# A change to a kernel

A Trainium2 kernel in raw Bass. Each change is traced through the code before it is run; then its result is given, and at the end why.

## The inputs

From the reference program:

~~~python
kernel_name = 'mk_xattn_seq_d2_seqx_r2_f949a3'
~~~

The reference program's inputs, by name, type and shape:

~~~text
x: float32 [8, 100, 640]
ctx_2048: float32 [8, 722, 1024]
fside_S_0: float32 [100]
L0_xattn_Wq: float32 [640, 640]
L0_xattn_Wk: float32 [640, 1024]
L0_xattn_Wv: float32 [640, 1024]
L0_xattn_Wk_ip: float32 [640, 1024]
L0_xattn_Wv_ip: float32 [640, 1024]
L0_xattn_Wo: float32 [640, 640]
L0_xattn_bo: float32 [640]
L1_xattn_Wq: float32 [640, 640]
L1_xattn_Wk: float32 [1024, 640]
L1_xattn_Wv: float32 [1024, 640]
L1_xattn_Wk_ip: float32 [1024, 640]
L1_xattn_Wv_ip: float32 [1024, 640]
L1_xattn_Wout: float32 [640, 640]
L1_xattn_bout: float32 [640]
~~~

## The kernel

This version passes the check below. Parts that the changes do not touch are left out, as marked.

~~~python
from contextlib import ExitStack
import concourse.bass as bass
import numpy as np
from concourse import mybir
ALU = mybir.AluOpType
ACT = mybir.ActivationFunctionType
AX = mybir.AxisListType
F32 = mybir.dt.float32
F32R = mybir.dt.float32r
F16 = mybir.dt.float16
BF16 = mybir.dt.bfloat16
I32 = mybir.dt.int32
RMAX = bass.bass_isa.ReduceOp.max
P = 128
B, S, C, CC = 8, 100, 640, 1024
TOK = 722
H, D = 20, 32
TEXT = 77
IP = TOK - TEXT
LAYERS = 2
HG = P // D
G = H // HG
KT = CC // P
CT = C // P
KEY = 108
NIP = -(-IP // KEY)
NT = 1 + NIP
TP = TEXT + 1
IPP = KEY * NIP
HALF = IPP // 2
LAST = IP - KEY * (NIP - 1)
TOKP = TP + IPP
Q4 = HG * S
VS = 3 * D + 2
PW = Q4 + 32
MT = B * S // 2
STEPS = B * G
SC = float(D) ** -0.5
SEM = 0.5
TINY = 1e-30
TOP = 2.0 ** 14
EXP_BITS = 0x7F800000
LOWEST = -3.0e38
def xattn_pair_kernel(nc, ctx_d, x_d, w_d, wq_d, wo_d, bias_d, mask_d, const_d, x1_d, out_d):
    with ExitStack() as stack:
        def sb(name, shape, dt):
            return stack.enter_context(nc.sbuf_tensor(name, shape, dt))
        def psum(name, shape, dt=F32):
            return stack.enter_context(nc.psum_tensor(name, shape, dt))
        def sem(name):
            return stack.enter_context(nc.semaphore(name))
# ... lines 52 to 71 left out
        k_hi = sb("k_hi", [P, 2, IPP], F32R)
        k_lo = sb("k_lo", [P, 2, IPP], F32R)
        kt32 = sb("kt32", [P, G, TP], F32)
        kt_hi = sb("kt_hi", [P, G, TP], F32R)
# ... lines 76 to 78 left out
        q_hi = sb("q_hi", [P, HG, S], F32R)
        q_lo = sb("q_lo", [P, HG, S], F32R)
        shift = sb("shift", [P, HG, S], F32R)
        sel = sb("sel", [P, 2, KEY], F32R)
# ... lines 83 to 89 left out
        mx = sb("mx", [S, P], F32)
        semq = sb("semq", [S, 2, HALF], F32)
        semk = sb("semk", [KEY, NIP, S], F32)
        ti = sb("ti", [P, 2, HALF], F32)
# ... lines 94 to 101 left out
        inv = sb("inv", [P, 4], F32)
        sm = sb("sm", [S, 4], F32)
        primer = sb("primer", [1, 16], F32)
        bankA, bankB = psum("bankA", [P, 512]), psum("bankB", [P, 512])
        rows = psum("rows", [P, 2, 512])
        st = psum("st", [P, 2, 512])
        pv = psum("pv", [P, 2, 512])
        banks = (bankA, bankB)
# ... lines 110 to 112 left out
        ctx_in, ctx_chain, ctx_high, ctx_low = sem("ctx_in"), sem("ctx_chain"), sem("ctx_high"), sem("ctx_low")
# ... lines 114 to 116 left out
        row_full, row_free = sem("row_full"), sem("row_free")
        kt_high, kt_low = sem("kt_high"), sem("kt_low")
        k_full, k_high, k_low = sem("k_full"), sem("k_high"), sem("k_low")
        v_full, vT_ok, vt_full = sem("v_full"), sem("vT_ok"), sem("vt_full")
        v_high, v_res, v_mid, v_parts = sem("v_high"), sem("v_res"), sem("v_mid"), sem("v_parts")
        qrow_ok, qbd_ok, q_high, q_low = sem("qrow_ok"), sem("qbd_ok"), sem("q_high"), sem("q_low")
        s_full, sadd, p_high, p_low = sem("s_full"), sem("sadd"), sem("p_high"), sem("p_low")
        pv_full, pv_read, norm, o_sum = sem("pv_full"), sem("pv_read"), sem("norm"), sem("o_sum")
        probs, pads, inv_ok = sem("probs"), sem("pads"), sem("inv_ok")
        PRIMED = (s_full, pv_full, p_high, p_low, row_free, vt_full, v_res, v_parts, q_low, pv_read, qrow_ok)
        def after(eng, s, n):
            eng.wait_ge(s, n + 1 if s in PRIMED else n)
        def row_uses(l, last):
            names = [(n, 0) for n in ("logit", "ti", "pT", "semq", "semk")] if l else []
            for g in range(G):
                names += [(n, g) for n in ("max0", "max1", "max2", "max3", "shift")]
                if g:
                    names.append(("oT", g - 1))
                if g == G - 2 and not (l and last):
                    names.append(("cmax", g))
            return names + ([] if last else [("kt", 0)]) + [("oT", G - 1)]
        USES = [1 + (B - 1) * len(row_uses(l, False)) + len(row_uses(l, True)) for l in range(LAYERS)]
        def is_last(i):
            return isinstance(i, int) and i == B - 1
        def row_use(l, i, name, g=0):
            if name == "kt" and isinstance(i, int):
                return sum(USES[:l])
            return i * len(row_uses(l, False)) + (sum(USES[:l]) + 1 + row_uses(l, is_last(i)).index((name, g)))
        def step(l, i, g):
            return i * G + (l * STEPS + g)
# ... lines 147 to 189 left out
        def _(pe):
# ... lines 191 to 216 left out
                    if half:
                        pe.wait_ge(q_evac, CT)
                linear(wq, lambda k: xh[:, k, :], 2 * l + half, q_evac)
            def pairs(out, hi_lo_w, hi_lo_x, n_k, each_k=None):
                for k in range(n_k):
                    if each_k:
                        each_k(k)
                    for m, (a, b) in enumerate(((0, 0), (0, 1), (1, 0))):
                        mm = nc.tensor.matmul(out, hi_lo_w[a](k), hi_lo_x[b](k), start=(k == 0 and m == 0),
                                              stop=(k == n_k - 1 and m == 2))
                return mm
            def weights(w, g):
                return [lambda k, t=t: t[:, w, k, g * P:(g + 1) * P] for t in (w_hi, w_lo)]
            def tokens(a, b):
                return [lambda k, t=t: t[:, k, a:b] for t in (c_hi, c_lo)]
            def k_text(l, i):
                after(pe, row_free, row_use(l, i, "kt"))
                for g in range(G):
                    mm = pairs(rows[:, 0, g * TP:(g + 1) * TP], weights(0, g), tokens(0, TP), KT)
                mm.then_inc(row_full, 1)
            def k_unit(l, i, g, c):
                u = step(l, i, g)
                after(pe, v_res, 2 * u)
                each = (lambda k: pe.wait_ge(ctx_low, i * KT + (KT * (l * B + 1) + k + 1))) if g == G and c == 0 else None
                pairs(banks[c][:, 0:HALF], weights(1, g % G), tokens(TP + c * HALF, TP + (c + 1) * HALF),
                      KT, each).then_inc(k_full, 1)
            def v_unit(l, i, g, c):
                u = step(l, i, g)
                pe.wait_ge(k_low, 2 * u + (c + 1))
                if c == 0:
                    pairs(bankA[:, 0:TP], weights(2, g % G), tokens(0, TP), KT)
                    mm = pairs(bankA[:, TP:TP + HALF], weights(3, g % G), tokens(TP, TP + HALF), KT)
                else:
                    mm = pairs(bankB[:, 0:HALF], weights(3, g % G), tokens(TP + HALF, TOKP), KT)
                mm.then_inc(v_full, 1)
            def v_turn(l, i, g, c):
                u = step(l, i, g)
                pe.wait_ge(vT_ok, 2 * u + (c + 1))
                for n, t in enumerate(range(4) if c == 0 else range(4, NT)):
                    a = TP + (t - 1) * KEY if t else 0
                    mm = nc.tensor.transpose(banks[c][0:KEY, n * P:(n + 1) * P], vT[:, a:a + KEY], ident)
                mm.then_inc(vt_full, 1)
            def max_scores(l, i, g, h):
                t = step(l, i, g)
                if h == 0:
                    pe.wait_ge(q_high, t + 1)
                    pe.wait_ge(k_high, 2 * t + 2)
                    pe.wait_ge(kt_high, i + (l * B + 1))
                after(pe, row_free, row_use(l, i, f"max{h}", g))
                nc.tensor.matmul(rows[0:S, 0, 0:HALF], q_hi[:, h, :], k_hi[:, g % 2, 0:HALF], start=True, stop=True)
                nc.tensor.matmul(rows[0:S, 0, HALF:HALF + TP], q_hi[:, h, :], kt_hi[:, g, :], start=True, stop=True)
                nc.tensor.matmul(rows[0:S, 1, 0:HALF], q_hi[:, h, :], k_hi[:, g % 2, HALF:IPP],
                                 start=True, stop=True).then_inc(row_full, 1)
            def max_turn(l, i, g):
                after(pe, row_free, row_use(l, i, "shift", g))
                nc.tensor.transpose(rows[:, 0, 0:S], mx[:], ident[0:S, 0:S]).then_inc(row_full, 1)
            def context_turn(l, i):
                pe.wait_ge(ctx_chain, i * 6 + (6 * (l * B + 1) + 1))
                after(pe, row_free, row_use(l, i, "cmax", G - 2))
                nc.tensor.transpose(rows[:, 0, 0:P], cs[:, 0:1].to_broadcast([P, P]), ident).then_inc(row_full, 1)
            def score_tile(l, i, g, j):
                t = step(l, i, g)
                if j == 0:
                    after(pe, q_low, t + 1)
                    pe.wait_ge(k_low, 2 * t + 2)
                    pe.wait_ge(kt_low, i + (l * B + 1))
                after(pe, p_high, t * NT + max(j - 1, 0))
                n = KEY if j else TP
                out = st[0:n, j % 2, 0:Q4]
                hi = k_hi[:, g % 2, (j - 1) * KEY:j * KEY] if j else kt_hi[:, g, :]
                lo = k_lo[:, g % 2, (j - 1) * KEY:j * KEY] if j else kt_lo[:, g, :]
                nc.tensor.matmul(out, hi, q_hi[:, :, :], start=True, stop=False)
                nc.tensor.matmul(out, hi, q_lo[:, :, :], start=False, stop=False)
                nc.tensor.matmul(out, lo, q_hi[:, :, :], start=False, stop=False)
                if j == 0:
                    after(pe, row_free, row_use(l, i, "shift", g) + 1)
                nc.tensor.matmul(out, sel[:, min(j, 1), 0:n], shift[:, :, :], start=False, stop=True).then_inc(s_full, 1)
            def weigh(l, i, g, half):
                t = step(l, i, g)
                if half == 0:
# ... lines 297 to 307 left out
                if half:
                    mm.then_inc(pv_full, 1)
            def o_turn(l, i, g):
                pe.wait_ge(o_sum, step(l, i, g) + 1)
                after(pe, row_free, row_use(l, i, "oT", g))
                nc.tensor.transpose(rows[:, 0, 0:S], acc[:, 0].rearrange("s h d -> s (h d)"),
                                    ident[0:S, 0:S]).then_inc(row_full, 1)
            def project(l, i, g):
                return (lambda: k_unit(l, i, g, 0), lambda: k_unit(l, i, g, 1), lambda: v_unit(l, i, g, 0),
                        lambda: v_unit(l, i, g, 1), lambda: v_turn(l, i, g, 0), lambda: v_turn(l, i, g, 1))
            def nothing():
                return (lambda: None,) * 6
            def semantic(l, i, k0):
                after(pe, qrow_ok, i + (l * B + 1))
                after(pe, row_free, row_use(l, i, "logit"))
                for g in range(G):
                    mm = nc.tensor.matmul(rows[0:S, 0, 0:TP], q_row[:, g, :], kt32[:, g, :],
                                          start=(g == 0), stop=(g == G - 1))
                mm.then_inc(row_full, 1)
                after(pe, row_free, row_use(l, i, "ti"))
                for c in range(2):
                    mm = pairs(rows[0:TP, c, 0:HALF], tokens(0, TP), tokens(TP + c * HALF, TP + (c + 1) * HALF), KT)
                mm.then_inc(row_full, 1)
                pe.wait_ge(probs, i * 5 + 5)
                after(pe, row_free, row_use(l, i, "pT"))
                nc.tensor.transpose(rows[:, 0, 0:S], mx[:], ident[0:S, 0:S]).then_inc(row_full, 1)
                after(pe, row_free, row_use(l, i, "semq"))
                for c in range(2):
                    mm = nc.tensor.matmul(rows[0:S, c, 0:HALF], pT[:], ti[0:TEXT, c, :], start=True, stop=True)
                mm.then_inc(row_full, 1)
                k0()
                after(pe, row_free, row_use(l, i, "semk"))
                tif = ti[0:TEXT].rearrange("p c t -> p (c t)")
                for j in range(NIP):
                    mm = nc.tensor.matmul(rows[0:KEY, j // 3, j % 3 * S:(j % 3 + 1) * S],
                                          tif[:, j * KEY:(j + 1) * KEY], pT[:], start=True, stop=True)
                mm.then_inc(row_full, 1)
            def row(l, i):
                for g in range(G):
                    new_row = g == G - 1 and not is_last(i)
                    units = project(l, i, g + 1) if g < G - 1 or new_row else nothing()
                    k0, k1, v0, v1, t0, t1 = nothing() if g == G - 1 else units
                    if l and g == 0:
                        semantic(l, i, k0)
                    else:
                        k0()
                    max_scores(l, i, g, 0)
                    if g:
                        weigh(l, i, g - 1, 0)
                    max_scores(l, i, g, 1)
                    if g:
                        weigh(l, i, g - 1, 1)
                    max_scores(l, i, g, 2)
                    k1()
                    max_scores(l, i, g, 3)
                    v0()
                    max_turn(l, i, g)
                    score_tile(l, i, g, 0)
                    if g:
                        o_turn(l, i, g - 1)
                    score_tile(l, i, g, 1)
                    if g == G - 2 and not (l and is_last(i)):
                        context_turn(l, i)
                    v1()
                    score_tile(l, i, g, 2)
                    score_tile(l, i, g, 3)
                    t0()
                    if new_row:
                        units[0]()
                    score_tile(l, i, g, 4)
                    score_tile(l, i, g, 5)
                    t1()
                    if new_row:
                        units[1]()
                    score_tile(l, i, g, 6)
                if new_row:
                    k_text(l, i)
                weigh(l, i, G - 1, 0), weigh(l, i, G - 1, 1)
                for unit in (units[2:4] if new_row else ()):
                    unit()
                o_turn(l, i, G - 1)
                for unit in (units[4:] if new_row else ()):
                    unit()
            pe.wait_ge(const_in, 64)
            for half in range(2):
                q_half(0, half)
            for l in range(LAYERS):
                pe.wait_ge(w_low, 8 * (l + 1))
                pe.wait_ge(q_evac, 2 * CT * (l + 1))
                pe.wait_ge(sel_ok, 2)
                pe.wait_ge(pads, l + 1)
                first = project(l, -1, G)
                first[0](), first[1]()
                k_text(l, -1)
                for unit in first[2:]:
                    unit()
                with pe.Fori(0, B - 1) as i:
                    row(l, i)
                row(l, B - 1)
# ... lines 407 to 409 left out
        def _(act):
# ... lines 411 to 422 left out
            def split_context(k):
                nc.scalar.activation(c_hi[:, k, :], ctx_raw[:, k, :], ACT.Copy, scale=cs[:, 4:5]).then_inc(ctx_high, 1)
# ... lines 425 to 430 left out
            def k_text(l, i):
                act.wait_ge(row_full, row_use(l, i, "kt") + 1)
                after(act, s_full, i * G * NT + (l * STEPS + G) * NT)
                nc.scalar.activation(kt32[:].rearrange("p g t -> p (g t)"), rows[:, 0, 0:G * TP], ACT.Copy,
                                     scale=inv[:, 0:1]).then_inc(row_free, 1)
                after(act, row_free, row_use(l, i, "kt") + 1)
                nc.scalar.activation(kt_hi[:], kt32[:], ACT.Copy).then_inc(kt_high, 1)
            def k_unit(l, i, g, c):
                u = step(l, i, g)
                act.wait_ge(k_full, 2 * u + (c + 1))
                if g == G and c == 0:
                    act.wait_ge(inv_ok, i + (l * B + 2))
                after(act, s_full, (u if g == G else u - 1) * NT)
                nc.scalar.activation(k_hi[:, g % G % 2, c * HALF:(c + 1) * HALF], banks[c][:, 0:HALF], ACT.Copy,
                                     scale=inv[:, 1:2]).then_inc(k_high, 1)
            def v_unit(l, i, g, c):
                u = step(l, i, g)
                act.wait_ge(v_full, 2 * u + (c + 1))
                after(act, vt_full, 2 * u)
                if c == 0:
                    nc.scalar.activation(vT[:, 0:TP], bankA[:, 0:TP], ACT.Copy, scale=inv[:, 2:3])
                    last = nc.scalar.activation(vT[:, TP:TP + HALF], bankA[:, TP:TP + HALF], ACT.Copy, scale=inv[:, 3:4])
                else:
                    last = nc.scalar.activation(vT[:, TP + HALF:TOKP], bankB[:, 0:HALF], ACT.Copy, scale=inv[:, 3:4])
                last.then_inc(vT_ok, 1)
            def v_turn(l, i, g, c):
                u = step(l, i, g)
                after(act, vt_full, 2 * u + (c + 1))
                after(act, pv_full, u if g == G else u - 1)
                a, b = (0, 4) if c == 0 else (4, NT)
                nc.scalar.activation(vst[0:KEY, g % G % 2, a:b, :, 0:D].rearrange("p t h d -> p (t h) d"),
                                     banks[c][0:KEY, 0:(b - a) * P].rearrange("p (n d) -> p n d", d=D),
                                     ACT.Copy).then_inc(v_high, 1)
# ... lines 464 to 482 left out
            def o_turn(l, i, g):
                act.wait_ge(row_full, row_use(l, i, "oT", g) + 1)
                nc.scalar.activation(qo[:, g, bass.ds(i * S, S)], rows[:, 0, 0:S], ACT.Copy).then_inc(row_free, 1)
            def project(l, i, g):
                return (lambda: k_unit(l, i, g, 0), lambda: k_unit(l, i, g, 1), lambda: v_unit(l, i, g, 0),
                        lambda: v_unit(l, i, g, 1), lambda: v_turn(l, i, g, 0), lambda: v_turn(l, i, g, 1))
            def nothing():
                return (lambda: None,) * 6
            def new_units(l, i):
                k0, k1, v0, v1, t0, t1 = project(l, i, G)
                k0(), k1()
                k_text(l, i)
                v0(), v1()
                if not isinstance(i, int):
                    o_turn(l, i, G - 1)
                t0(), t1()
            def row(l, i):
                if l:
                    act.wait_ge(row_full, row_use(l, i, "logit") + 1)
                    act.wait_ge(probs, i * 5 + 2)
                    nc.scalar.activation(mx[:, 0:TEXT], rows[0:S, 0, 0:TEXT], ACT.Exp, bias=sm[:, 1:2],
                                         scale=SC).then_inc(row_free, 1)
                for g in range(G):
                    k0, k1, v0, v1, t0, t1 = project(l, i, g + 1) if g < G - 1 else nothing()
                    new_context = g == G - 1 and not (l and is_last(i))
                    q_high_part(l, i, g)
                    k0()
                    if new_context:
                        act.wait_ge(ctx_chain, i * 6 + 6 * (l * B + 2))
                        for k in range(KT):
                            split_context(k)
                    k1()
                    v0()
                    exps(l, i, g, 0)
                    if g:
                        o_turn(l, i, g - 1)
                    exps(l, i, g, 1)
                    v1()
                    exps(l, i, g, 2)
                    exps(l, i, g, 3)
                    t0()
                    exps(l, i, g, 4)
                    exps(l, i, g, 5)
                    t1()
                    exps(l, i, g, 6)
                if is_last(i):
                    o_turn(l, i, G - 1)
                else:
                    new_units(l, i)
            load_weight(0, 0)
            act.wait_ge(ctx_chain, 6)
            for k in range(KT):
                split_context(k)
# ... lines 536 to 580 left out
            def v_turn(l, i, g, c):
                u = step(l, i, g)
                after(pool, v_res, 2 * u + (c + 1))
                a, b = (0, 4) if c == 0 else (4, NT)
                n = (b - a) * HG
                rest = v_rest[0:KEY, 0:n * D].rearrange("p (n d) -> p n d", d=D)
                one = ones[0:KEY, 0:1].unsqueeze(2).to_broadcast([KEY, n, D])
                mid, low = (vst[0:KEY, g % G % 2, a:b, :, m * D:(m + 1) * D].rearrange("p t h d -> p (t h) d")
                            for m in (1, 2))
                nc.gpsimd.tensor_tensor(mid, rest, one, ALU.mult).then_inc(v_mid, 1)
                pool.wait_ge(v_mid, 2 * u + (c + 1))
                nc.gpsimd.tensor_tensor(low, rest, mid, ALU.subtract).then_inc(v_parts, 1)
# ... lines 593 to 595 left out
            def row(l, i):
                for g in range(1, G):
                    q_spread(l, i, g)
                    v_turn(l, i, g, 0), v_turn(l, i, g, 1)
                if not is_last(i):
                    new_units(l, i)
# ... lines 602 to 618 left out
        def _(dve):
# ... lines 620 to 640 left out
            def context_part(n, k):
                if k == 0:
                    dve.wait_ge(ctx_in, n * 16 + 16)
                nc.vector.tensor_reduce(cparts[:, k:k + 1], ctx_raw[:, k, :], AX.X, ALU.max,
                                        apply_absolute_value=True).then_inc(ctx_parts, 1)
            def context_max(n):
                dve.wait_ge(ctx_parts, n * KT + KT)
                nc.vector.tensor_reduce(cs[:, 0:1], cparts[:], AX.X, ALU.max).then_inc(ctx_chain, 1)
            def context_turn(l, i):
                dve.wait_ge(row_full, row_use(l, i, "cmax", G - 2) + 1)
                nc.vector.tensor_reduce(cs[:, 1:2], rows[:, 0, 0:P], AX.X, ALU.max).then_inc(ctx_chain, 1)
                dve.wait_ge(ctx_chain, i * 6 + (6 * (l * B + 1) + 2))
                nc.vector.tensor_copy(cs[:, 6:7], cs[:, 1:2]).then_inc(row_free, 1)
            def context_scale(n):
                scale_chain(cs, ctx_chain, n * 6, cs[:, 4:5], cs[:, 5:6])
            def split_context(n, k):
                dve.wait_ge(ctx_high, n * KT + (k + 1))
                nc.vector.scalar_tensor_tensor(c_lo[:, k, :], ctx_raw[:, k, :], cs[:, 4:5], c_hi[:, k, :],
                                               ALU.mult, ALU.subtract).then_inc(ctx_low, 1)
# ... lines 660 to 666 left out
            def k_text(l, i):
                dve.wait_ge(kt_high, i + (l * B + 2))
                nc.vector.tensor_tensor(kt_lo[:], kt32[:], kt_hi[:].bitcast(F32), ALU.subtract).then_inc(kt_low, 1)
            def k_unit(l, i, g, c):
                u = step(l, i, g)
                dve.wait_ge(k_high, 2 * u + (c + 1))
                a, b = c * HALF, (c + 1) * HALF
                nc.vector.scalar_tensor_tensor(k_lo[:, g % G % 2, a:b], banks[c][:, 0:HALF], inv[:, 1:2],
                                               k_hi[:, g % G % 2, a:b].bitcast(F32), ALU.mult, ALU.subtract).then_inc(k_low, 1)
            def v_turn(l, i, g, c):
                u = step(l, i, g)
                dve.wait_ge(v_high, 2 * u + (c + 1))
                after(dve, v_parts, 2 * u + c)
                a, b = (0, 4) if c == 0 else (4, NT)
                n = b - a
                nc.vector.tensor_tensor(v_rest[0:KEY, 0:n * P].rearrange("p (n d) -> p n d", d=D),
                                        banks[c][0:KEY, 0:n * P].rearrange("p (n d) -> p n d", d=D),
                                        vst[0:KEY, g % G % 2, a:b, :, 0:D].rearrange("p t h d -> p (t h) d"),
                                        ALU.subtract).then_inc(v_res, 1)
            def q_low_part(l, i, g):
                dve.wait_ge(q_high, step(l, i, g) + 1)
                nc.vector.tensor_tensor(q_lo[:], qbd[:], q_hi[:].bitcast(F32), ALU.subtract).then_inc(q_low, 1)
            def maxima(l, i, g, h):
                dve.wait_ge(row_full, row_use(l, i, f"max{h}", g) + 1)
                nc.vector.tensor_reduce(mx[:, h:h + 1], rows[0:S, 0, HALF:HALF + TP], AX.X, ALU.max)
                if l:
                    last = nc.vector.tensor_tensor_reduce(out=ti[0:S], in0=rows[0:S, :, 0:HALF], in1=semq[:], scale=1.0,
                                                          scalar=LOWEST, op0=ALU.add, op1=ALU.max,
                                                          accum_out=mx[:, HG + h:HG + h + 1])
                else:
                    last = nc.vector.tensor_reduce(mx[:, HG + h:HG + h + 1], rows[0:S, :, 0:HALF], AX.XY, ALU.max)
                last.then_inc(row_free, 1)
            def shift_build(l, i, g):
                dve.wait_ge(row_full, row_use(l, i, "shift", g) + 1)
                after(dve, s_full, step(l, i, g) * NT)
                nc.vector.tensor_tensor(shift[:], rows[:, 0, 0:S].unsqueeze(1).to_broadcast([P, HG, S]),
                                        nmask.unsqueeze(2).to_broadcast([P, HG, S]), ALU.mult).then_inc(row_free, 1)
            def add_semantic(l, i, g, j):
                t = step(l, i, g)
# ... lines 706 to 733 left out
            def project(l, i, g):
                return (lambda: k_unit(l, i, g, 0), lambda: k_unit(l, i, g, 1), lambda: v_turn(l, i, g, 0),
                        lambda: v_turn(l, i, g, 1))
            def new_scale(l, i):
                if l or not isinstance(i, int):
                    dve.wait_ge(vT_ok, 2 * step(l, i, G))
                dve.wait_ge(ctx_chain, i * 6 + 6 * (l * B + 2))
                nc.vector.tensor_scalar(inv[:], winv[:], cs[:, 5:6], None, ALU.mult).then_inc(inv_ok, 1)
            def new_units(l, i):
                k0, k1, t0, t1 = project(l, i, G)
                k0(), k1()
                k_text(l, i)
                if not isinstance(i, int):
                    normalise(l, i, G - 1)
                t0(), t1()
            def semantic(l, i):
                dve.wait_ge(row_full, row_use(l, i, "logit") + 1)
                nc.vector.tensor_reduce(sm[:, 0:1], rows[0:S, 0, 0:TEXT], AX.X, ALU.max).then_inc(probs, 1)
                dve.wait_ge(probs, i * 5 + 1)
                nc.vector.tensor_scalar(sm[:, 1:2], sm[:, 0:1], -SC, None, ALU.mult).then_inc(probs, 1)
                q_low_part(l, i, 0)
                after(dve, row_free, row_use(l, i, "logit") + 1)
                nc.vector.tensor_reduce(sm[:, 2:3], mx[:, 0:TEXT], AX.X, ALU.add).then_inc(probs, 1)
                dve.wait_ge(probs, i * 5 + 3)
                nc.vector.reciprocal(sm[:, 3:4], sm[:, 2:3]).then_inc(probs, 1)
                dve.wait_ge(probs, i * 5 + 4)
                nc.vector.tensor_scalar(mx[:, 0:TEXT], mx[:, 0:TEXT], sm[:, 3:4], None, ALU.mult).then_inc(probs, 1)
                dve.wait_ge(row_full, row_use(l, i, "ti") + 1)
                nc.vector.tensor_scalar(ti[0:TP], rows[0:TP, :, 0:HALF], cs[0:TP, 5:6], cs[0:TP, 5:6],
                                        ALU.mult, ALU.mult).then_inc(row_free, 1)
                dve.wait_ge(row_full, row_use(l, i, "pT") + 1)
                nc.vector.tensor_copy(pT[:], rows[0:TEXT, 0, 0:S]).then_inc(row_free, 1)
                dve.wait_ge(row_full, row_use(l, i, "semq") + 1)
                nc.vector.tensor_scalar(semq[:], rows[0:S, :, 0:HALF], SEM, None, ALU.mult).then_inc(row_free, 1)
                dve.wait_ge(row_full, row_use(l, i, "semk") + 1)
                nc.vector.tensor_scalar(semk[:].rearrange("p (b t) q -> p b (t q)", b=2),
                                        rows[0:KEY, :, 0:NIP // 2 * S], SEM, None, ALU.mult).then_inc(row_free, 1)
            def row(l, i):
                for g in range(G):
                    k0, k1, t0, t1 = project(l, i, g + 1) if g < G - 1 else (lambda: None,) * 4
                    new_context = not (l and is_last(i))
                    splits = iter(range(KT)) if g == G - 1 and new_context else iter(())
                    def split(count):
                        for _, k in zip(range(count), splits):
                            split_context(i + (l * B + 1), k)
                    if l and g == 0:
                        semantic(l, i)
                    else:
                        q_low_part(l, i, g)
                    k0()
                    if g == G - 1 and not is_last(i):
                        new_scale(l, i)
                    maxima(l, i, g, 0)
                    split(1)
                    maxima(l, i, g, 1)
                    split(1)
                    maxima(l, i, g, 2)
                    if g:
                        normalise(l, i, g - 1)
                    maxima(l, i, g, 3)
                    k1()
                    shift_build(l, i, g)
                    split(1)
                    for j in range(NT):
                        if l and j < NT - 1:
                            add_semantic(l, i, g, j + 1)
                        prob_low(l, i, g, j)
                        if g == G - 2 and j == 1 and new_context:
                            context_turn(l, i)
                            context_scale(i + (l * B + 1))
                        if j == 3:
                            t0()
                        if j == 5:
                            t1()
                        if j < 2:
                            split(2 + j)
                        if g == 2 and new_context:
                            context_part(i + (l * B + 1), j)
                    if g == 2 and new_context:
                        context_part(i + (l * B + 1), NT)
                        context_max(i + (l * B + 1))
                if is_last(i):
# ... lines 816 to 818 left out
            dve.wait_ge(const_in, 64)
            nc.vector.tensor_copy(sel[:].rearrange("p a k -> p (a k)"), sel_raw).then_inc(sel_ok, 1)
            nc.vector.memset(mx[:], 0.0).then_inc(sel_ok, 1)
            for k in range(KT):
# ... lines 823 to 842 left out
def kernel(x, ctx_2048, fside_S_0, L0_xattn_Wq, L0_xattn_Wk, L0_xattn_Wv, L0_xattn_Wk_ip, L0_xattn_Wv_ip,
# ... lines 844 to 855 left out
    weights = [np.asarray(w).T for w in (L0_xattn_Wk, L0_xattn_Wk_ip, L0_xattn_Wv, L0_xattn_Wv_ip)]
# ... lines 857 to 877 left out
    ins = [nc.dram_tensor(n, a.shape, mybir.dt.from_np(a.dtype), kind="ExternalInput").ap() for n, a in arrays.items()]
    x1 = nc.dram_tensor("x1_dram", (2, P, CT, MT), F32, kind="Internal").ap()
    out = nc.dram_tensor("out_dram", (2, P, CT, MT), F32, kind="ExternalOutput").ap()
# ... lines 881 to 884 left out
~~~

## The check

Each version is built for the chip and then run in the instruction-level simulator with its race detector on. The run must end, and the outputs must be finite and agree with the reference within bounds. A version can fail by a data race, a semaphore race, a deadlock, NaN or inf, wrong values, a read of memory that it has not written, or a refusal by the build. The simulator fills memory that was never written with NaN and refuses most reads of bytes that still belong to an earlier tile. The race detector takes semaphore waits and drains, with what follows from them, as order. Queue order serves between TensorE's matmuls and transposes, except in the row-tile case below; on another engine it does not order a compute instruction's write after an earlier compute instruction's read, whatever the distance. It also counts as data races, when nothing orders them, two engines on one PSUM bank and 32-partition quadrant, reads included; two matmuls from different row tiles of one tiling mode into one bank and quadrant; and two Pool instructions in which different Q7 cores both read or both write the same 16 partitions, the cores being counted from each operand's start partition. A wait on an engine's compute instruction covers its earlier compute instructions. Most reads of SBUF or PSUM bytes last written under another tensor's name are refused, padding included.

## Change 1, to the kernel above

~~~diff
--- before.py
+++ after.py
@@ -35,6 +35,7 @@
 PW = Q4 + 32
 MT = B * S // 2
 STEPS = B * G
+EARLY = 2
 SC = float(D) ** -0.5
 SEM = 0.5
 TINY = 1e-30
@@ -102,7 +103,8 @@
         inv = sb("inv", [P, 4], F32)
         sm = sb("sm", [S, 4], F32)
         primer = sb("primer", [1, 16], F32)
-        bankA, bankB = psum("bankA", [P, 512]), psum("bankB", [P, 512])
+        proj = psum("proj", [P, 2, 512])
+        bankA, bankB = proj[:, 0, :], proj[:, 1, :]
         rows = psum("rows", [P, 2, 512])
         st = psum("st", [P, 2, 512])
         pv = psum("pv", [P, 2, 512])
@@ -132,7 +134,7 @@
                 names += [(n, g) for n in ("max0", "max1", "max2", "max3", "shift")]
                 if g:
                     names.append(("oT", g - 1))
-                if g == G - 2 and not (l and last):
+                if g == G - 3 and not (l and last):
                     names.append(("cmax", g))
             return names + ([] if last else [("kt", 0)]) + [("oT", G - 1)]
         USES = [1 + (B - 1) * len(row_uses(l, False)) + len(row_uses(l, True)) for l in range(LAYERS)]
@@ -217,13 +219,13 @@
                     if half:
                         pe.wait_ge(q_evac, CT)
                 linear(wq, lambda k: xh[:, k, :], 2 * l + half, q_evac)
-            def pairs(out, hi_lo_w, hi_lo_x, n_k, each_k=None):
-                for k in range(n_k):
+            def pairs(out, hi_lo_w, hi_lo_x, ks=range(KT), each_k=None):
+                for k in ks:
                     if each_k:
                         each_k(k)
                     for m, (a, b) in enumerate(((0, 0), (0, 1), (1, 0))):
                         mm = nc.tensor.matmul(out, hi_lo_w[a](k), hi_lo_x[b](k), start=(k == 0 and m == 0),
-                                              stop=(k == n_k - 1 and m == 2))
+                                              stop=(k == KT - 1 and m == 2))
                 return mm
             def weights(w, g):
                 return [lambda k, t=t: t[:, w, k, g * P:(g + 1) * P] for t in (w_hi, w_lo)]
@@ -232,23 +234,30 @@
             def k_text(l, i):
                 after(pe, row_free, row_use(l, i, "kt"))
                 for g in range(G):
-                    mm = pairs(rows[:, 0, g * TP:(g + 1) * TP], weights(0, g), tokens(0, TP), KT)
+                    mm = pairs(rows[:, 0, g * TP:(g + 1) * TP], weights(0, g), tokens(0, TP))
                 mm.then_inc(row_full, 1)
-            def k_unit(l, i, g, c):
+            def k_unit(l, i, g, c, ks=range(KT)):
                 u = step(l, i, g)
-                after(pe, v_res, 2 * u)
+                if ks[0] == 0:
+                    after(pe, v_res, 2 * u - (0 if c or isinstance(i, int) and i < 0 else 1))
                 each = (lambda k: pe.wait_ge(ctx_low, i * KT + (KT * (l * B + 1) + k + 1))) if g == G and c == 0 else None
-                pairs(banks[c][:, 0:HALF], weights(1, g % G), tokens(TP + c * HALF, TP + (c + 1) * HALF),
-                      KT, each).then_inc(k_full, 1)
-            def v_unit(l, i, g, c):
+                mm = pairs(banks[c][:, 0:HALF], weights(1, g % G), tokens(TP + c * HALF, TP + (c + 1) * HALF), ks, each)
+                if ks[-1] == KT - 1:
+                    mm.then_inc(k_full, 1)
+            def v_unit(l, i, g, c, part):
                 u = step(l, i, g)
-                pe.wait_ge(k_low, 2 * u + (c + 1))
+                if part == 0:
+                    pe.wait_ge(k_low, 2 * u + (c + 1))
                 if c == 0:
-                    pairs(bankA[:, 0:TP], weights(2, g % G), tokens(0, TP), KT)
-                    mm = pairs(bankA[:, TP:TP + HALF], weights(3, g % G), tokens(TP, TP + HALF), KT)
+                    if part == 0:
+                        pairs(bankA[:, 0:TP], weights(2, g % G), tokens(0, TP))
+                    mm = pairs(bankA[:, TP:TP + HALF], weights(3, g % G), tokens(TP, TP + HALF),
+                               (range(0, 3), range(3, KT))[part])
                 else:
-                    mm = pairs(bankB[:, 0:HALF], weights(3, g % G), tokens(TP + HALF, TOKP), KT)
-                mm.then_inc(v_full, 1)
+                    mm = pairs(bankB[:, 0:HALF], weights(3, g % G), tokens(TP + HALF, TOKP),
+                               (range(0, KT // 2), range(KT // 2, KT))[part])
+                if part:
+                    mm.then_inc(v_full, 1)
             def v_turn(l, i, g, c):
                 u = step(l, i, g)
                 pe.wait_ge(vT_ok, 2 * u + (c + 1))
@@ -262,17 +271,21 @@
                     pe.wait_ge(q_high, t + 1)
                     pe.wait_ge(k_high, 2 * t + 2)
                     pe.wait_ge(kt_high, i + (l * B + 1))
-                after(pe, row_free, row_use(l, i, f"max{h}", g))
-                nc.tensor.matmul(rows[0:S, 0, 0:HALF], q_hi[:, h, :], k_hi[:, g % 2, 0:HALF], start=True, stop=True)
-                nc.tensor.matmul(rows[0:S, 0, HALF:HALF + TP], q_hi[:, h, :], kt_hi[:, g, :], start=True, stop=True)
-                nc.tensor.matmul(rows[0:S, 1, 0:HALF], q_hi[:, h, :], k_hi[:, g % 2, HALF:IPP],
+                two = g == G - 1
+                after(pe, row_free, row_use(l, i, f"max{h}", g) - (1 if two and h else 0))
+                if two and h == 1:
+                    after(pe, v_res, 2 * t + 2)
+                out = proj if two and h % 2 else rows
+                nc.tensor.matmul(out[0:S, 0, 0:HALF], q_hi[:, h, :], k_hi[:, g % 2, 0:HALF], start=True, stop=True)
+                nc.tensor.matmul(out[0:S, 0, HALF:HALF + TP], q_hi[:, h, :], kt_hi[:, g, :], start=True, stop=True)
+                nc.tensor.matmul(out[0:S, 1, 0:HALF], q_hi[:, h, :], k_hi[:, g % 2, HALF:IPP],
                                  start=True, stop=True).then_inc(row_full, 1)
             def max_turn(l, i, g):
                 after(pe, row_free, row_use(l, i, "shift", g))
                 nc.tensor.transpose(rows[:, 0, 0:S], mx[:], ident[0:S, 0:S]).then_inc(row_full, 1)
             def context_turn(l, i):
                 pe.wait_ge(ctx_chain, i * 6 + (6 * (l * B + 1) + 1))
-                after(pe, row_free, row_use(l, i, "cmax", G - 2))
+                after(pe, row_free, row_use(l, i, "cmax", G - 3))
                 nc.tensor.transpose(rows[:, 0, 0:P], cs[:, 0:1].to_broadcast([P, P]), ident).then_inc(row_full, 1)
             def score_tile(l, i, g, j):
                 t = step(l, i, g)
@@ -280,7 +293,10 @@
                     after(pe, q_low, t + 1)
                     pe.wait_ge(k_low, 2 * t + 2)
                     pe.wait_ge(kt_low, i + (l * B + 1))
-                after(pe, p_high, t * NT + max(j - 1, 0))
+                if l and j > 2:
+                    pe.wait_ge(sadd, (t - STEPS) * NIP + (j - 2))
+                else:
+                    after(pe, p_high, t * NT + max(j - 1, 0))
                 n = KEY if j else TP
                 out = st[0:n, j % 2, 0:Q4]
                 hi = k_hi[:, g % 2, (j - 1) * KEY:j * KEY] if j else kt_hi[:, g, :]
@@ -288,9 +304,12 @@
                 nc.tensor.matmul(out, hi, q_hi[:, :, :], start=True, stop=False)
                 nc.tensor.matmul(out, hi, q_lo[:, :, :], start=False, stop=False)
                 nc.tensor.matmul(out, lo, q_hi[:, :, :], start=False, stop=False)
+            def add_shift(l, i, g, j):
+                n = KEY if j else TP
                 if j == 0:
                     after(pe, row_free, row_use(l, i, "shift", g) + 1)
-                nc.tensor.matmul(out, sel[:, min(j, 1), 0:n], shift[:, :, :], start=False, stop=True).then_inc(s_full, 1)
+                nc.tensor.matmul(st[0:n, j % 2, 0:Q4], sel[:, min(j, 1), 0:n], shift[:, :, :],
+                                 start=False, stop=True).then_inc(s_full, 1)
             def weigh(l, i, g, half):
                 t = step(l, i, g)
                 if half == 0:
@@ -313,81 +332,84 @@
                 nc.tensor.transpose(rows[:, 0, 0:S], acc[:, 0].rearrange("s h d -> s (h d)"),
                                     ident[0:S, 0:S]).then_inc(row_full, 1)
             def project(l, i, g):
-                return (lambda: k_unit(l, i, g, 0), lambda: k_unit(l, i, g, 1), lambda: v_unit(l, i, g, 0),
-                        lambda: v_unit(l, i, g, 1), lambda: v_turn(l, i, g, 0), lambda: v_turn(l, i, g, 1))
-            def nothing():
-                return (lambda: None,) * 6
-            def semantic(l, i, k0):
+                return {
+                    "K0": lambda: k_unit(l, i, g, 0), "K1": lambda: k_unit(l, i, g, 1),
+                    "K1a": lambda: k_unit(l, i, g, 1, range(0, KT // 2)),
+                    "K1b": lambda: k_unit(l, i, g, 1, range(KT // 2, KT)),
+                    "V0a": lambda: v_unit(l, i, g, 0, 0), "V0b": lambda: v_unit(l, i, g, 0, 1),
+                    "V1a": lambda: v_unit(l, i, g, 1, 0), "V1b": lambda: v_unit(l, i, g, 1, 1),
+                    "T0": lambda: v_turn(l, i, g, 0), "T1": lambda: v_turn(l, i, g, 1),
+                    "PVa": lambda: weigh(l, i, g - 2, 0), "PVb": lambda: weigh(l, i, g - 2, 1),
+                }
+            def semantic(l, i, unit):
                 after(pe, qrow_ok, i + (l * B + 1))
                 after(pe, row_free, row_use(l, i, "logit"))
                 for g in range(G):
                     mm = nc.tensor.matmul(rows[0:S, 0, 0:TP], q_row[:, g, :], kt32[:, g, :],
                                           start=(g == 0), stop=(g == G - 1))
                 mm.then_inc(row_full, 1)
+                unit["K0"]()
                 after(pe, row_free, row_use(l, i, "ti"))
                 for c in range(2):
-                    mm = pairs(rows[0:TP, c, 0:HALF], tokens(0, TP), tokens(TP + c * HALF, TP + (c + 1) * HALF), KT)
+                    mm = pairs(rows[0:TP, c, 0:HALF], tokens(0, TP), tokens(TP + c * HALF, TP + (c + 1) * HALF))
                 mm.then_inc(row_full, 1)
                 pe.wait_ge(probs, i * 5 + 5)
                 after(pe, row_free, row_use(l, i, "pT"))
                 nc.tensor.transpose(rows[:, 0, 0:S], mx[:], ident[0:S, 0:S]).then_inc(row_full, 1)
+                unit["K1a"]()
                 after(pe, row_free, row_use(l, i, "semq"))
                 for c in range(2):
                     mm = nc.tensor.matmul(rows[0:S, c, 0:HALF], pT[:], ti[0:TEXT, c, :], start=True, stop=True)
                 mm.then_inc(row_full, 1)
-                k0()
+                unit["K1b"]()
                 after(pe, row_free, row_use(l, i, "semk"))
                 tif = ti[0:TEXT].rearrange("p c t -> p (c t)")
                 for j in range(NIP):
                     mm = nc.tensor.matmul(rows[0:KEY, j // 3, j % 3 * S:(j % 3 + 1) * S],
                                           tif[:, j * KEY:(j + 1) * KEY], pT[:], start=True, stop=True)
                 mm.then_inc(row_full, 1)
+            FIRST = {0: ("K0", "K1", "V0a", "V0b", "V1a", "V1b", "T0", "T1"),
+                     1: ("V0a", "V0b", "V1a", "", "V1b", "", "T0", "T1")}
+            MIDDLE = ("K0", "PVa PVb", "K1", "V0a", "V0b", "V1a V1b", "T0", "T1")
+            LAST_STEP = ("", "", "PVa", "PVb", "", "", "", "")
             def row(l, i):
                 for g in range(G):
-                    new_row = g == G - 1 and not is_last(i)
-                    units = project(l, i, g + 1) if g < G - 1 or new_row else nothing()
-                    k0, k1, v0, v1, t0, t1 = nothing() if g == G - 1 else units
+                    unit = project(l, i, g + 1)
+                    places = [names.split() for names in
+                              (FIRST[l] if g == 0 else LAST_STEP if g == G - 1 else MIDDLE)]
+                    def fill(place):
+                        for name in places[place]:
+                            unit[name]()
+                    if g == G - 1 and not is_last(i):
+                        places[6], places[7] = ["K0"], ["K1"]
                     if l and g == 0:
-                        semantic(l, i, k0)
-                    else:
-                        k0()
-                    max_scores(l, i, g, 0)
-                    if g:
-                        weigh(l, i, g - 1, 0)
-                    max_scores(l, i, g, 1)
-                    if g:
-                        weigh(l, i, g - 1, 1)
-                    max_scores(l, i, g, 2)
-                    k1()
-                    max_scores(l, i, g, 3)
-                    v0()
+                        semantic(l, i, unit)
+                    for h in range(HG):
+                        fill(h)
+                        max_scores(l, i, g, h)
+                    fill(4)
                     max_turn(l, i, g)
-                    score_tile(l, i, g, 0)
+                    score_tile(l, i, g, 0), score_tile(l, i, g, 1)
+                    add_shift(l, i, g, 0), add_shift(l, i, g, 1)
                     if g:
                         o_turn(l, i, g - 1)
-                    score_tile(l, i, g, 1)
-                    if g == G - 2 and not (l and is_last(i)):
+                    if g == G - 3 and not (l and is_last(i)):
                         context_turn(l, i)
-                    v1()
-                    score_tile(l, i, g, 2)
-                    score_tile(l, i, g, 3)
-                    t0()
-                    if new_row:
-                        units[0]()
-                    score_tile(l, i, g, 4)
-                    score_tile(l, i, g, 5)
-                    t1()
-                    if new_row:
-                        units[1]()
-                    score_tile(l, i, g, 6)
-                if new_row:
+                    for j in range(2, NT):
+                        if j % 2 == 0:
+                            fill(5 + (j - 2) // 2)
+                        score_tile(l, i, g, j)
+                        add_shift(l, i, g, j)
+                if is_last(i):
+                    weigh(l, i, G - 1, 0), weigh(l, i, G - 1, 1)
+                    o_turn(l, i, G - 1)
+                else:
                     k_text(l, i)
-                weigh(l, i, G - 1, 0), weigh(l, i, G - 1, 1)
-                for unit in (units[2:4] if new_row else ()):
-                    unit()
-                o_turn(l, i, G - 1)
-                for unit in (units[4:] if new_row else ()):
-                    unit()
+                    weigh(l, i, G - 1, 0), weigh(l, i, G - 1, 1)
+                    for name in ("V0a", "V0b", "V1a", "T0", "V1b"):
+                        unit[name]()
+                    o_turn(l, i, G - 1)
+                    unit["T1"]()
             pe.wait_ge(const_in, 64)
             for half in range(2):
                 q_half(0, half)
@@ -397,10 +419,10 @@
                 pe.wait_ge(sel_ok, 2)
                 pe.wait_ge(pads, l + 1)
                 first = project(l, -1, G)
-                first[0](), first[1]()
+                first["K0"](), first["K1"]()
                 k_text(l, -1)
-                for unit in first[2:]:
-                    unit()
+                for name in ("V0a", "V0b", "V1a", "T0", "V1b", "T1"):
+                    first[name]()
                 with pe.Fori(0, B - 1) as i:
                     row(l, i)
                 row(l, B - 1)
@@ -492,10 +514,10 @@
                 k0, k1, v0, v1, t0, t1 = project(l, i, G)
                 k0(), k1()
                 k_text(l, i)
-                v0(), v1()
+                v0(), t0(), v1()
                 if not isinstance(i, int):
                     o_turn(l, i, G - 1)
-                t0(), t1()
+                t1()
             def row(l, i):
                 if l:
                     act.wait_ge(row_full, row_use(l, i, "logit") + 1)
@@ -504,12 +526,10 @@
                                          scale=SC).then_inc(row_free, 1)
                 for g in range(G):
                     k0, k1, v0, v1, t0, t1 = project(l, i, g + 1) if g < G - 1 else nothing()
-                    new_context = g == G - 1 and not (l and is_last(i))
                     q_high_part(l, i, g)
                     k0()
-                    if new_context:
-                        act.wait_ge(ctx_chain, i * 6 + 6 * (l * B + 2))
-                        for k in range(KT):
+                    if g == G - 1 and not (l and is_last(i)):
+                        for k in range(EARLY, KT):
                             split_context(k)
                     k1()
                     v0()
@@ -525,6 +545,10 @@
                     exps(l, i, g, 5)
                     t1()
                     exps(l, i, g, 6)
+                    if g == G - 2 and not (l and is_last(i)):
+                        act.wait_ge(ctx_chain, i * 6 + 6 * (l * B + 2))
+                        for k in range(EARLY):
+                            split_context(k)
                 if is_last(i):
                     o_turn(l, i, G - 1)
                 else:
@@ -647,7 +671,7 @@
                 dve.wait_ge(ctx_parts, n * KT + KT)
                 nc.vector.tensor_reduce(cs[:, 0:1], cparts[:], AX.X, ALU.max).then_inc(ctx_chain, 1)
             def context_turn(l, i):
-                dve.wait_ge(row_full, row_use(l, i, "cmax", G - 2) + 1)
+                dve.wait_ge(row_full, row_use(l, i, "cmax", G - 3) + 1)
                 nc.vector.tensor_reduce(cs[:, 1:2], rows[:, 0, 0:P], AX.X, ALU.max).then_inc(ctx_chain, 1)
                 dve.wait_ge(ctx_chain, i * 6 + (6 * (l * B + 1) + 2))
                 nc.vector.tensor_copy(cs[:, 6:7], cs[:, 1:2]).then_inc(row_free, 1)
@@ -688,13 +712,16 @@
                 nc.vector.tensor_tensor(q_lo[:], qbd[:], q_hi[:].bitcast(F32), ALU.subtract).then_inc(q_low, 1)
             def maxima(l, i, g, h):
                 dve.wait_ge(row_full, row_use(l, i, f"max{h}", g) + 1)
-                nc.vector.tensor_reduce(mx[:, h:h + 1], rows[0:S, 0, HALF:HALF + TP], AX.X, ALU.max)
+                if l and h and g == G - 1:
+                    after(dve, row_free, row_use(l, i, f"max{h}", g))
+                src = proj if g == G - 1 and h % 2 else rows
+                nc.vector.tensor_reduce(mx[:, h:h + 1], src[0:S, 0, HALF:HALF + TP], AX.X, ALU.max)
                 if l:
-                    last = nc.vector.tensor_tensor_reduce(out=ti[0:S], in0=rows[0:S, :, 0:HALF], in1=semq[:], scale=1.0,
+                    last = nc.vector.tensor_tensor_reduce(out=ti[0:S], in0=src[0:S, :, 0:HALF], in1=semq[:], scale=1.0,
                                                           scalar=LOWEST, op0=ALU.add, op1=ALU.max,
                                                           accum_out=mx[:, HG + h:HG + h + 1])
                 else:
-                    last = nc.vector.tensor_reduce(mx[:, HG + h:HG + h + 1], rows[0:S, :, 0:HALF], AX.XY, ALU.max)
+                    last = nc.vector.tensor_reduce(mx[:, HG + h:HG + h + 1], src[0:S, :, 0:HALF], AX.XY, ALU.max)
                 last.then_inc(row_free, 1)
             def shift_build(l, i, g):
                 dve.wait_ge(row_full, row_use(l, i, "shift", g) + 1)
@@ -746,7 +773,7 @@
                 if not isinstance(i, int):
                     normalise(l, i, G - 1)
                 t0(), t1()
-            def semantic(l, i):
+            def semantic(l, i, k0, k1):
                 dve.wait_ge(row_full, row_use(l, i, "logit") + 1)
                 nc.vector.tensor_reduce(sm[:, 0:1], rows[0:S, 0, 0:TEXT], AX.X, ALU.max).then_inc(probs, 1)
                 dve.wait_ge(probs, i * 5 + 1)
@@ -758,6 +785,7 @@
                 nc.vector.reciprocal(sm[:, 3:4], sm[:, 2:3]).then_inc(probs, 1)
                 dve.wait_ge(probs, i * 5 + 4)
                 nc.vector.tensor_scalar(mx[:, 0:TEXT], mx[:, 0:TEXT], sm[:, 3:4], None, ALU.mult).then_inc(probs, 1)
+                k0()
                 dve.wait_ge(row_full, row_use(l, i, "ti") + 1)
                 nc.vector.tensor_scalar(ti[0:TP], rows[0:TP, :, 0:HALF], cs[0:TP, 5:6], cs[0:TP, 5:6],
                                         ALU.mult, ALU.mult).then_inc(row_free, 1)
@@ -768,6 +796,7 @@
                 dve.wait_ge(row_full, row_use(l, i, "semk") + 1)
                 nc.vector.tensor_scalar(semk[:].rearrange("p (b t) q -> p b (t q)", b=2),
                                         rows[0:KEY, :, 0:NIP // 2 * S], SEM, None, ALU.mult).then_inc(row_free, 1)
+                k1()
             def row(l, i):
                 for g in range(G):
                     k0, k1, t0, t1 = project(l, i, g + 1) if g < G - 1 else (lambda: None,) * 4
@@ -777,28 +806,29 @@
                         for _, k in zip(range(count), splits):
                             split_context(i + (l * B + 1), k)
                     if l and g == 0:
-                        semantic(l, i)
+                        semantic(l, i, k0, k1)
                     else:
                         q_low_part(l, i, g)
-                    k0()
+                        k0()
                     if g == G - 1 and not is_last(i):
                         new_scale(l, i)
                     maxima(l, i, g, 0)
-                    split(1)
                     maxima(l, i, g, 1)
-                    split(1)
+                    if 0 < g < G - 1:
+                        normalise(l, i, g - 1)
                     maxima(l, i, g, 2)
-                    if g:
+                    if not (l and g == 0):
+                        k1()
+                    maxima(l, i, g, 3)
+                    shift_build(l, i, g)
+                    split(2)
+                    if g == G - 1:
                         normalise(l, i, g - 1)
-                    maxima(l, i, g, 3)
-                    k1()
-                    shift_build(l, i, g)
-                    split(1)
                     for j in range(NT):
                         if l and j < NT - 1:
                             add_semantic(l, i, g, j + 1)
                         prob_low(l, i, g, j)
-                        if g == G - 2 and j == 1 and new_context:
+                        if g == G - 3 and j == 1 and new_context:
                             context_turn(l, i)
                             context_scale(i + (l * B + 1))
                         if j == 3:
@@ -806,10 +836,10 @@
                         if j == 5:
                             t1()
                         if j < 2:
-                            split(2 + j)
-                        if g == 2 and new_context:
+                            split(3)
+                        if g == 1 and new_context:
                             context_part(i + (l * B + 1), j)
-                    if g == 2 and new_context:
+                    if g == 1 and new_context:
                         context_part(i + (l * B + 1), NT)
                         context_max(i + (l * B + 1))
                 if is_last(i):
~~~

### Trace

1. Hunks in order. Constants: G=5, HG=4, KT=8, NIP=6, NT=7, TP=78, HALF=324, STEPS=40.
- `EARLY = 2` added.
- bankA and bankB become the two banks of one tensor `proj`.
- `row_uses`: "cmax" moves to g=2.
- `pairs` takes a range `ks`.
- PE `k_unit`, `v_unit` split into parts; the `v_res` wait of K0 drops by one.
- PE `max_scores`: at g=4, heads 1 and 3 write `proj`; `row_free` wait lowered by one; new `v_res` wait.
- PE `context_turn`: index G-3.
- PE `score_tile`: for l=1, j>2 waits `sadd` instead of `p_high`; the fourth matmul becomes `add_shift`.
- PE `semantic`, `row` and prologue reordered by place tables.
- ACT `new_units` order v0, t0, v1, t1; `split_context` of k=0,1 moves to the end of g=3.
- DVE: `context_turn` index, `maxima` source, k0/k1 inside `semantic`, `row` reordered, `context_part` at g=1.

2. PSUM total: proj, rows, st, pv at two banks each, eight as before. Accumulation groups: split units keep `start` only at k=0, and interleaved matmuls go to other banks (V0a in bankA, V1a and V1b around T0 in bankB). st tiles 0 and 1 are separate banks, so `add_shift` finds its bits set. Closed.

3. K0's lowered wait. With project g+1, u=t+1. K0 waits `v_res` ≥ 2u-1, the DVE t0 of unit u-1, the last bankA read, which itself waited `v_high`. K1 waits 2u, the bankB read. For i=-1, K0 keeps 2u: l=0 gives u=0. Each bank is covered by its own count.

4. `proj` at g=4. h=1 waits `v_res` ≥ 2t+2, both turns of unit t. h=1 waits row_use(max1)-1, which is max0's index; h=2 waits for max0's read of rows; h=3 waits for max1's read of proj. K0 at `places[6]` follows `max_turn`, which waited for max3's `row_free`. On DVE, the WAW on `ti` for l=1 is closed by `after(dve, row_free, row_use(l, i, f"max{h}", g))`. The first `tensor_reduce` is covered by the wait on the later instruction.

5. Deadlock at l=0, g=0 (FIRST[0]). PE: K0, max0, K1, max1, V0a (k_low 2u+1, DVE k0 before maxima0), max2, V0b, max3, V1a (k_low 2u+2). DVE k1 comes after maxima2 and needs ACT k1, which needs K1. T0 needs ACT v0; T1 needs ACT v1, after exps 1, with V1b issued before tile 2. ACT t0 follows exps 3 and needs T0, issued before tile 4. No cycle.

6. l=1, g=0. PE: logit, K0, ti, pT, K1a, semq, K1b, semk. DVE k0 follows the probs chain and needs ACT k0, which follows the logit Exp and `q_high_part`. DVE k1 after semk needs K1b, issued before semk. V0a, V0b, V1a then find `k_low`. This runs.

7. MIDDLE, g=1..3. PVa, PVb come before max1; V0a precedes max3 and waits DVE k0; V1a precedes tile 2, after DVE k1. `normalise(g-1)` follows maxima1 and PVb is already issued. At g=4 PVa and PVb precede max2 and max3; `normalise` follows `split(2)`, and PE `o_turn` waits `o_sum`. `split(2)` needs `ctx_high` for k=0,1, issued at the end of g=3. ACT k=2..7 at g=4 start need nothing new. DVE finishes `split(3)` twice by j=1, total 8, before K0 at j=4 needs `ctx_low`. Bodies of `weigh` and `normalise` are left out.

8. "cmax" order. PE at g=2: shift, oT(1), cmax, matching `row_uses`. `context_turn` waits `ctx_chain` from `context_max`, now at the end of DVE g=1. DVE reads it at g=2, j=1. The counts hold.

9. Does the early split overwrite `c_hi` while PE still reads it? The last readers for row i are unit g=4's K and V matmuls, issued during g=3. ACT v1 at g=3 waits `v_full` 2u+2, incremented by V1b, the last of them; matmuls complete in program order (the Trainium skill, TensorE: Matmul & The Clock Gate). The early split comes later on ACT. DVE `c_lo` writes wait `ctx_high`. Closed.

10. `cs` reuse. `context_scale` at g=2 rewrites `cs[:, 4:6]`. ACT's last `split_context` of the previous row precedes increments that DVE waited on. DVE's reads of `cs[:, 4:5]` and `cs[0:TP, 5:6]` incremented `ctx_low` and `row_free`, which PE waited on before the cmax transpose that DVE waits for. `new_scale` reads `cs[:, 5:6]` for the new context and is unchanged. The wait on `vT_ok` 2*step(l,i,G) still covers unit g=4's reads of `inv`.

11. `ctx_raw`: `context_part` waits `ctx_in`. The lines that issue that DMA are left out. The moved reads of `cparts` and `cs[:, 0:1]` keep their chain.

12. Do reordered K writes hit `k_hi` while read? ACT `k_unit` waits `s_full` (u-1)*NT, unchanged, and `add_shift` still increments after the tile's matmuls. For g==G, u*NT: unit slot 0 against g=4's slot 0? With i=0, l=0: u=5, wait 35, all seven tiles of t=4. PE K0 at `places[6]`, before tile 4, and K1 before tile 6 write the banks only; ACT `new_units` runs after exps 6. No cycle.

13. Row tail. PE: k_text, weigh, V0a, V0b, V1a, T0, V1b, o_turn, T1. ACT: k0, k1, k_text, v0, t0, v1, o_turn, t1. T0 overwrites bankA after `vT_ok` 2u+1. T0 reads `vT[:, a:a+KEY]` for t=0..3, the last ending at 78+324=402, inside v0's range. ACT t0 waits `pv_full` u, from the weigh already issued. ACT v1 writes `vT[:, 402:]`, disjoint from T0's reads. DVE t0 follows `normalise`, and PE o_turn needs only that. Sound.

14. st reuse for l=1, j>2. The wait is `sadd` ≥ (t-40)*6 + j-2: at t=40, j=3, count 1, the add for tile 1, which shares bank 1. That closes the bank if `add_semantic` is the only reader of st for IP tiles. For j=2, `p_high` t*NT+1 covers tile 0. At j=0 and j=1 the wait is `p_high` t*NT, all earlier exps. The readers in `add_semantic` and `exps` are left out; `sadd` is not in PRIMED and the plain `wait_ge` fits that.

15. Tiles 0 and 1 are issued before `add_shift`. They read q and k only; `q_lo`, `shift` rewrites wait on `s_full` as printed in `shift_build`. Bank 1 writes overlap no reader until `s_full`.

16. `mx` and the row start. `max_turn` waits max3's `row_free`, later than all maxima writes. At g=4 maxima0 now writes `mx` after max0's `row_full`, which follows the previous `max_turn` on PE. Heads write disjoint columns. The next row's K0 (u=t+1 at g=0) waits `v_res` 2u-1, the tail's t0, and DVE issues it before its g=0 work.

17. Names: `LAST_STEP` does not shadow `LAST`; `unit` at the row tail is project(l,i,G). `ks[0]` works on ranges; the `v_res` expression subtracts a Python int.

18. Weighing. No printed line yields a certain fault. The riskiest new access is the odd heads' write of `proj` at g=4, closed by `after(pe, v_res, 2 * t + 2)` and the lowered `row_free` wait; next is the `sadd` wait, whose reader lies in left-out lines, and the earlier demand for `ctx_in`. A race in those places remains possible; the forecast is that the version passes.

Verdict before the run: it passes the check (chance of passing: 62 in 100).

### Result

The version passed the check.

## Why change 1 passed

A near version failed with a data race:

~~~text
RaceCondition: Single-core race (core 0)
WRITE(ti) without proper synchronization with prior op WRITE(ti) which is DVE instruction #1545, but this WRITE is only synchronized with DVE instructions through #1540.
Prior Instruction I-10347 : DVE TENSOR_TENSOR_REDUCE_ADD_MAX out=[dt.float32@ti_set:[[648, 100], [1, 648]], dt.float32@mx_set+4:[[128, 100], [1, 1]]] in=[dt.float32@rows_set:[[1024, 100], [512, 2], [1, 324]], dt.float32@semq_set:[[648, 100], [1, 648]], -300000000000000000000000000000000000000, 1] isa_opcode=174 verify=True op_name=TENSOR_TENSOR_REDUCE_ADD_MAX rd1_en=True subdim=0 shape=CustomDveShape.TTSS imm2=0.0 row=1 perf_max=0 stateful=False 
[cut]
~~~

From that version to this one:

~~~diff
--- before.py
+++ after.py
@@ -713,4 +713,6 @@
             def maxima(l, i, g, h):
                 dve.wait_ge(row_full, row_use(l, i, f"max{h}", g) + 1)
+                if l and h and g == G - 1:
+                    after(dve, row_free, row_use(l, i, f"max{h}", g))
                 src = proj if g == G - 1 and h % 2 else rows
                 nc.vector.tensor_reduce(mx[:, h:h + 1], src[0:S, 0, HALF:HALF + TP], AX.X, ALU.max)
~~~

The weakest place was DVE `maxima` in layer 1, where every head's `tensor_tensor_reduce` writes `out=ti[0:S]`. In the earlier kernel these writes were ordered through PE. `max_scores` for head h waited on the `row_free` incremented by head h-1's write, and DVE waited on head h's `row_full`.

The change lowers that PE wait by `(1 if two and h else 0)` at `g == G - 1`. Head 1's matmuls no longer wait for head 0's read, so the chain misses the preceding `ti` write. The added `after(dve, row_free, row_use(l, i, f"max{h}", g))` waits for that increment directly.

The near version lacks this line and raced: WRITE(ti) against WRITE(ti). The prior instruction I-10347 reads `rows_set` and accumulates into `mx_set+4`, which is `HG + 0`, so it is head 0. The second write is not named; it is likely head 1's. It was synchronized only through DVE #1540, while the prior write is #1545.

The deciding rule comes from the message: two DVE writes of the same bytes need a wait or an explicit drain, and queue order does not count. The Trainium skill ("VectorE: DVE Perf Modes") measures stale same-engine reads after writes, but gives no measurement of a write after a write. Behaviour on the chip: not run.

The trace in hindsight. Step 4 decided it: it traced the lowered `row_free` wait and named the DVE line that closes the `ti` write. Step 18 ranked other accesses as riskiest and omitted `ti`.

Step 15 is false in part: "`q_lo`, `shift` rewrites wait on `s_full`". Only `shift_build` does. The printed `q_low_part` waits on `q_high` at `step(l, i, g) + 1`, so the cover for `q_lo` rests on the left-out `q_high_part`. Step 13 overstates where it says that PE `o_turn` "needs only that": besides `o_sum` it waits on `row_free` for the use before "oT", which in the row tail is the copy in ACT's `k_text`.

Steps 6, 7, 11 and 14 rested on left-out lines (`q_high_part`, `weigh`, `normalise`, the `ctx_in` DMA, `add_semantic`, `exps`). The pass settles the `sadd` and `ctx_in` doubts for the simulator only.

To carry over. When double-buffering a PSUM region lowers a producer's wait by one, list every consumer-side order that ran through that wait. This includes repeated writes by one engine to a throwaway `out=` tile; check that each is still ordered after the one before, directly or through another engine, by a wait or an explicit drain.
